# A change to a kernel

A Trainium2 kernel in raw Bass. Each change is traced through the code before it is run; then its result is given, and at the end why.

## The inputs

From the reference program:

~~~python
kernel_name = 'mk_early_fusion_d1_tok_img512_r4_66f2b7'
~~~

The reference program's inputs, by name, type and shape:

~~~text
x: float32 [32, 128, 50, 3]
txt: float32 [32, 128, 128]
L0_tok_W0: float32 [3, 64]
L0_tok_as0: float32 [4, 16]
L0_tok_ad0: float32 [4, 16]
L0_tok_bg0: float32 [64]
L0_tok_R0: float32 [3, 64]
L0_tok_g0: float32 [64]
L0_tok_b0: float32 [64]
L0_tok_W1: float32 [64, 128]
L0_tok_as1: float32 [4, 32]
L0_tok_ad1: float32 [4, 32]
L0_tok_bg1: float32 [128]
L0_tok_R1: float32 [64, 128]
L0_tok_g1: float32 [128]
L0_tok_b1: float32 [128]
L0_tok_W2: float32 [128, 64]
L0_tok_as2: float32 [4, 16]
L0_tok_ad2: float32 [4, 16]
L0_tok_bg2: float32 [64]
L0_tok_R2: float32 [128, 64]
L0_tok_g2: float32 [64]
L0_tok_b2: float32 [64]
L0_tok_fpW: float32 [3200, 128]
L0_tok_fpb: float32 [128]
L0_tok_fng: float32 [128]
L0_tok_fnb: float32 [128]
L0_tok_edge_index: int32 [2, 148]
L0_attn_w_k1: float32 [128, 128]
L0_attn_w_k2: float32 [128, 128]
L0_attn_w_v1: float32 [128, 128]
L0_attn_w_v2: float32 [128, 128]
L0_attn_w_q1: float32 [128, 128]
L0_attn_w_q2: float32 [128, 128]
L0_attn_conv_k_w: float32 [128, 1, 4]
L0_attn_conv_k_b: float32 [128]
L0_attn_conv_v_w: float32 [128, 1, 4]
L0_attn_conv_v_b: float32 [128]
L0_attn_conv_q_w: float32 [128, 1, 4]
L0_attn_conv_q_b: float32 [128]
L0_attn_gate_d_w: float32 [128, 128]
L0_attn_gate_d_b: float32 [128]
L0_attn_gate_lr_w: float32 [128, 128]
L0_attn_gate_lr_b: float32 [128]
L0_attn_gate_m_w: float32 [128, 128]
L0_attn_gate_m_b: float32 [128]
L0_attn_w_out: float32 [128, 128]
L0_attn_mem_w1: float32 [256, 128]
L0_attn_mem_w2: float32 [128, 256]
L0_attn_mom1: float32 [256, 128]
L0_attn_mom2: float32 [128, 256]
L0_ffn_router_w: float32 [8, 128]
L0_ffn_w1: float32 [8, 512, 128]
L0_ffn_b1: float32 [8, 512]
L0_ffn_w2: float32 [8, 128, 512]
L0_ffn_b2: float32 [8, 128]
~~~

## The kernel

This version passes the check below. Parts that the changes do not touch are left out, as marked.

~~~python
import math
import numpy as np
import concourse.bass as bass
from concourse import mybir
from contextlib import ExitStack
G, J, DIN = 4096, 50, 3
HEADS = 4
F0, F1, F2 = 64, 128, 64
P = 128
GH = 2
STEPS = G // (P * GH)
J_EDGES = 2 * (J - 1) + J
CJ = 4
NCH = (J + CJ - 1) // CJ
NCOL = CJ * P
# ... lines 16 to 18 left out
NG = (NCH + 3) // 4
NT0 = 4 * (NG - 1) + J - CJ * CJ * (NG - 1)
NT = [NT0, GH * NCH, NCH]
T0 = [0, NT0, NT0 + GH * NCH]
TASKS = NT0 + 3 * NCH
AGG = 3 * NCH
PAIRS = [(n + 1) // 2 for n in NT]
P0 = [0, PAIRS[0], PAIRS[0] + PAIRS[1]]
NPAIR = sum(PAIRS)
BATCHES = [(n + 3) // 4 for n in NT]
B0 = [0, BATCHES[0], BATCHES[0] + BATCHES[1]]
NBATCH = sum(BATCHES)
SQN = 6
TOK = GH * 2 * P
SQT = TASKS - (NT0 + 1) // 2
SQP = (NT0 + 1) // 2
E, FF = 8, 512
MT = FF // P
# ... lines 37 to 51 left out
def build(nc, A, out):
# ... lines 53 to 55 left out
    with ctx:
        def sb(name, shape, dt=fp32):
            return ctx.enter_context(nc.sbuf_tensor(name, shape, dt))
        def sem(name):
            return ctx.enter_context(nc.semaphore(name))
# ... lines 61 to 128 left out
        S = R[:, 0:NS12].rearrange("p (a j r) -> p a j r", a=GH, r=SW)
# ... lines 130 to 149 left out
        Xn = x2(y0 + 4096, TOK).rearrange("p (t d) -> p t d", d=P)
# ... lines 151 to 175 left out
        SQ = sb("SQ", [P, SQN, NCOL])
        EH = J_EDGES // 2
        EN = SQ[0:EH, 1, 0:4]
        HOT_S = SQ[0:EH, 0, 0:2 * J].rearrange("e (t j) -> e t j", t=2)
        HOT_D = SQ[0:EH, 0, 2 * J:2 * J + 2 * JP].rearrange("e (t j) -> e t j", t=2)
        CHAIN = SQ[0:J, 2, 0:J]
# ... lines 182 to 186 left out
        GK = SQ[:, 0, 2 * P:2 * P + JP]
        XJ = SQ[:, 1, 0:2 * P].rearrange("p (g n) -> p g n", g=GH)
        HG = SQ[:, 0, 0:2 * P].rearrange("p (g n) -> p g n", g=GH)
# ... lines 190 to 201 left out
        HN = sb("HN", [P, 4, P])
        Ho = sb("Ho", [P, 4, P])
        st = sb("st", [P, 4, 6])
        mv = sb("mv", [P, 4, 2])
        rs, rv, rt = sb("rs", [P, 4]), sb("rv", [P, 4]), sb("rt", [P, 4])
        XT2 = sb("XT2", [P, TOK])
        router = sb("router", [P, 4 * 32])
        LG, PB, top, gtmp = (router[:, k:k + 32].rearrange("p (t e) -> p t e", t=4) for k in range(0, 128, 32))
        mx4 = sb("mx4", [P, 4])
        den4 = sb("den4", [P, 4])
# ... lines 212 to 218 stand in the diff
        bA = [[bank[1], bank[2]], [bank[6], bank[7]]]
        bZ = [bank[3], bank[4]]
        bZ0 = [bank[6], bank[7], bank[3], bank[4]]
        bR = [banks[:, 1:3, :], banks[:, 6:8, :]]
        def score_copies(l, b):
            if b == 3:
# ... lines 225 to 244 left out
                return X1c[:, CJ * g:CJ * g + CJ, j * P:j * P + 2 * P]
            if l == 1:
                o = m * NCOL
                return X2[:, :, o:o + joints(m) * P]
            o, e = 2 * m * NCOL, min(2 * (m + 1) * NCOL, J * P)
            return X1[:, o:e]
# ... lines 251 to 256 stand in the diff
        c_early = sem("c_early")
        c_loaded = sem("c_loaded")
        raw_ok = sem("raw_ok")
        setup_ps = sem("setup_ps")
        setup_sb = sem("setup_sb")
        seeded = sem("seeded")
# ... lines 263 to 270 left out
        exp_ok = sem("exp_ok")
# ... lines 272 to 279 left out
        s_ok = sem("s_ok")
# ... lines 281 to 286 left out
        d_sb = sem("d_sb")
        t_ok = sem("t_ok")
# ... lines 289 to 291 left out
        v_ps = sem("v_ps")
        vw_sb = sem("vw_sb")
        vt_ps = sem("vt_ps")
# ... lines 295 to 304 left out
        xt_sb = sem("xt_sb")
# ... lines 306 to 322 left out
        nb_ps = sem("nb_ps")
        kn_ok = sem("kn_ok")
        mh_ps = sem("mh_ps")
        mh_sb = sem("mh_sb")
        rt_ps = sem("rt_ps")
# ... lines 328 to 333 stand in the diff
        gate_ok = sem("gate_ok")
        gt_ps = sem("gt_ps")
        gt_sb = sem("gt_sb")
        bo_ps = sem("bo_ps")
        hid_ps = sem("hid_ps")
        hid_sb = sem("hid_sb")
# ... lines 340 to 342 left out
        dve_link = sem("dve_link")
# ... lines 344 to 362 left out
        def _(sp):
            for primed in (g_use, y_ok, ho_ok, eo_ps, d_ps, acc_ok, hid_sb, t_ok, stored):
# ... lines 365 to 379 left out
            def store(t):
                sp.wait_ge(acc_ok, t * E + E + 1)
# ... lines 382 to 408 left out
        def _(pool):
# ... lines 410 to 425 left out
            def scores_0(w):
# ... lines 427 to 440 left out
                TT(dX0[:, :, 1:J, :].rearrange("p a j d -> p a (j d)"),
                   X0[:, :, 1:J, :].rearrange("p a j d -> p a (j d)"),
                   X0[:, :, 0:J - 1, :].rearrange("p a j d -> p a (j d)"), ALU.subtract)
# ... lines 444 to 455 left out
            def squares_0(s):
                for n in range(0, NT0, 2):
                    cols = task0(n)[2] * P
                    pool.wait_ge(zs_ok, s * TASKS + n + 1)
                    if n >= SQN:
                        pool.wait_ge(v_ps, s * NBATCH + (n - SQN) // 4 + 1)
# ... lines 462 to 468 stand in the diff
                        o = gh * JP * HEADS
                        last = TT(DD[:, sign, o:o + JP * HEADS].rearrange("p (q m h) -> p q m h", q=CJ, h=HEADS),
                                  own, other, ALU.subtract)
                last.then_inc(dd_ok, 1)
            def difference_1(s, c):
                n, o = joints(c) * P, c * NCOL
                pool.wait_ge(d_ps, s * AGG + (GH * (c - 1) + 1 if c >= 2 else 1))
                k = n if c + 1 < NCH else n - P
                last = TT(DX[:, c % 2, 0:k], X1[:, o + P:o + P + k], X1[:, o:o + k], ALU.subtract)
                if k < n:
                    last = TT(DX[:, c % 2, k:n], X1[:, o + k:o + n], X1[:, o + k:o + n], ALU.subtract)
                last.then_inc(dx_ok, 1)
            def take_behind(s, l, n):
                c, gh = task(l, n)
                k, cols, o = T0[l] - NT0 + n, joints(c) * P, c * NCOL
                pool.wait_ge(zt_ok, s * AGG + k + 1)
                dst = X2[:, gh, o:o + cols] if l == 1 else X1[:, o:o + cols]
                TT(dst, dst, TQ[:, k % 3, 0:cols], ALU.subtract).then_inc(zs_ok, 1)
            def layer_1(s):
# ... lines 488 to 492 left out
                for n in range(NT[1]):
# ... lines 494 to 503 left out
            def iteration(s, nxt):
# ... lines 505 to 510 left out
                for n in range(NT[2]):
# ... lines 512 to 540 left out
        def _(pe):
# ... lines 542 to 574 left out
            def neighbours_any(s, l):
                nt = NT[l]
# ... lines 577 to 634 left out
            def variance(s, l, i):
                base = T0[l]
                tasks = range(4 * i, min(4 * i + 4, NT[l]))
# ... lines 638 to 640 left out
                else:
                    pe.wait_ge(sq_ok, s * SQT + NT0 // 2 + base - NT0 + tasks[-1] + 1)
                for n in tasks:
                    q, cols = n % 4, width(l, n)
                    v = V1[:, VR - 1 - i:2 * VR - 1 - i] if l == 1 else V2[:, VR - 2 - 2 * i:2 * VR - 2 - 2 * i]
                    last = mm(bV[32 * q:32 * q + 32, 0:cols], v, SQ[:, n % SQN, 0:cols],
                              start=(i == 0), stop=(n + 4 >= NT[l]), skip_group_check=True)
                last.then_inc(v_ps, 1)
# ... lines 649 to 669 left out
            def spread_rstd(s, l, m):
                if m >= 2:
                    pe.wait_ge(u_ok, s * NPAIR + P0[l] + m - 1)
                for n in range(2 * m, min(2 * m + 2, NT[l])):
# ... lines 674 to 727 left out
            def scores_taken(s, l):
                pe.wait_ge(s_ok, s * 2 + l)
            def alpha_parts(s, l, warm):
                pe.wait_ge(exp_ok, s * 7 + 3 * l + 1)
# ... lines 732 to 751 left out
            def product_d(s, l, n):
                c, gh = task(l, n)
                k, cols = T0[l] - NT0 + n, joints(c) * P
                o = c * NCOL
                if k > 0:
                    pe.wait_ge(d_sb, s * AGG + k)
                if l == 1:
                    pe.wait_ge(dx_ok, s * NCH + c + 1)
                    mm(bD[:, 0:cols], W1[64 * gh:64 * gh + 64, :], DX[64 * gh:64 * gh + 64, c % 2, 0:cols],
                       start=True, stop=True).then_inc(d_ps, 1)
                else:
                    mm(bD[0:64, 0:cols], W2[:], X2[:, 0, o:o + cols], start=True, stop=True)
                    mm(bD[64:128, 0:cols], W2[:], X2[:, 1, o:o + cols], start=True, stop=True)\
                        .then_inc(d_ps, 1)
            def spread_alpha(s, l, n):
                c, gh = task(l, n)
                k, cols = T0[l] - NT0 + n, joints(c) * P
                if k >= 2:
                    pe.wait_ge(t_ok, s * AGG + k)
# ... lines 771 to 780 left out
            def own(s, l, n, chain):
                c, gh = task(l, n)
                k, cols = T0[l] + n, joints(c) * P
                o = c * NCOL
                z = bZ[k % 2]
                if chain:
                    if n >= 2:
                        pe.wait_ge(zt_ok, s * AGG + k - NT0 - 1)
                else:
                    pe.wait_ge(zs_ok, s * TASKS + k - 1)
                    if k - NT0 >= 2:
                        pe.wait_ge(sq_ok, s * SQT + NT0 // 2 + k - NT0 - 1)
# ... lines 793 to 799 left out
            def minus_mean(s, l, n):
                c, gh = task(l, n)
                k, cols = T0[l] + n, joints(c) * P
# ... lines 803 to 813 left out
            def plus_neighbours(s, l, n):
                c, gh = task(l, n)
                k, cols = T0[l] + n, joints(c) * P
                pe.wait_ge(t_ok, s * AGG + k - NT0 + 2)
                mm(bZ[k % 2][:, 0:cols], (C1 if l == 1 else C2)[:], TA[:, (k - NT0) % 2, 0:cols],
                   start=False, stop=True, skip_group_check=(l == 2)).then_inc(z_ps, 1)
            def graph_layer_any(s, l):
                for n in range(NT[l] + 1):
                    if n < NT[l]:
                        own(s, l, n, False)
                        plus_neighbours(s, l, n)
                    if n > 3 and n % 4 == 0 or n == NT[l]:
                        variance(s, l, (n - 1) // 4)
            def graph_layer(s, l, tail, moe):
                e = 0 if l == 1 else 4
                if l == 1:
                    product_d(s, l, 0)
                alphas_ready(s, l)
# ... lines 832 to 839 stand in the diff
                        if l == 1 and moe:
                            added(s - 2, 7)
                    own(s, l, n, True)
                    minus_mean(s, l, n)
                    if l == 1 and n == 5 and tail:
                        token_columns(s - 1, bank[5])
                    if l == 1 and n == 7 and tail:
                        token_logits(s - 1)
                    if l == 1 and n == 9 and tail:
                        pe.wait_ge(lgm_ok, s)
                        variance(s, l, 0)
# ... lines 851 to 862 stand in the diff
            def token_logits(t):
                pe.wait_ge(xt_sb, t * 2 + 2)
                for q in range(4):
                    last = mm(bank[5][:, 8 * q:8 * q + 8], XT2[:, q * P:q * P + P], rw[:], start=True, stop=True)
                last.then_inc(lg_ps, 1)
            def up(t, e, units=range(MT)):
                for m in units:
                    k = e * MT + m
                    if m >= 2 or e == 7:
                        pe.wait_ge(hid_sb, t * E * MT + k)
                    mm(hidden_bank(e, m), w1[:, k * P:k * P + P], XT2[:], start=True, stop=True).then_inc(hid_ps, 1)
            def down(t, e, units=range(MT)):
                b = bank[expert_bank(e)]
                for m in units:
                    k = e * MT + m
                    pe.wait_ge(hid_sb, t * E * MT + k + 2)
                    for q in range(4):
                        last = mm(b[:, q * P:q * P + P], HD[:, m, q * P:q * P + P], w2[:, k * P:k * P + P],
                                  start=(m == 0 and q == 0), stop=(m == MT - 1), skip_group_check=True)
                if MT - 1 in units:
                    last.then_inc(eo_ps, 1)
            def added(t, e):
                pe.wait_ge(acc_ok, t * E + e + 2)
            def hidden_done(t, e):
                pe.wait_ge(hid_sb, t * E * MT + e * MT + MT + 1)
            def gate_rows(t):
                pe.wait_ge(gate_ok, t + 1)
                for q in range(4):
                    last = nc.tensor.transpose(bank[5][0:E, q * P:q * P + P], gate[:, q, :], ident)
                last.then_inc(gt_ps, 1)
            def expert_bias(t):
                pe.wait_ge(gt_sb, t + 1)
                for q in range(4):
                    last = mm(bank[5][:, q * P:q * P + P], GT[0:E, q * P:q * P + P], b2, start=True, stop=True)
# ... lines 897 to 901 left out
            def window(w, main, tail, moe):
                t = w - 1
                if main:
                    pe.wait_ge(yt_sb, w * 4 + 4)
                    for n in range(NT0):
# ... lines 907 to 914 left out
                    variance(w, 0, BATCHES[0] - 1)
# ... lines 916 to 918 left out
                if tail:
                    pe.wait_ge(h_ok, t + 1)
                    columns_of(Xn, bank[1])
                    pe.wait_ge(xt_sb, t * 2 + 1)
# ... lines 923 to 954 left out
                if tail:
# ... lines 956 to 962 left out
                    for q in range(4):
                        last = mm(bank[0][:, q * P:q * P + P], rs[:, q:q + 1].to_broadcast([P, P]), ident,
# ... lines 965 to 999 left out
                if main and tail:
                    if moe:
                        pe.wait_ge(hid_sb, t * E * MT + 1)
# ... lines 1003 to 1013 left out
            def experts(t):
                pe.wait_ge(lgm_ok, t + 1)
                for e in range(E):
# ... lines 1017 to 1027 left out
            def iteration(s, tail, moe, nxt):
                t = s - 1
                graph_layer(s, 1, tail, moe)
# ... lines 1031 to 1056 left out
                product_d(s, 2, 0)
# ... lines 1058 to 1074 left out
                graph_layer(s, 2, tail, moe)
# ... lines 1076 to 1147 left out
        def _(act):
            A_ = nc.scalar.activation
            act.wait_ge(setup_ps, 1)
            A_(W0bd[:], bank[3][:, 0:P], ACT.Copy)
            A_(sel1[:].rearrange("p j f -> p (j f)"), sel1f[:], ACT.Copy)
            A_(sel2[:].rearrange("p j f -> p (j f)"), sel2f[:], ACT.Copy)
            for part in range(3):
                r = slice(VR * part, VR * part + VR)
                A_(oh[r, :], ident[r, r], ACT.Copy)
            A_(one[:], ones[:, 0:1], ACT.Copy)
            A_(identb[:], ident[:], ACT.Copy).then_inc(setup_sb, 1)
            def softmax_any(s, l):
                for again in range(2):
                    with act.Fori(0, J) as jp:
                        if l == 1 and again:
                            A_(XJ[:, 0, :], X1[:, bass.ds(jp * P, P)], ACT.Copy).then_inc(g_xj, 1)
                        if l == 2 and again:
                            A_(XJ, X2[:, :, bass.ds(jp * P, P)], ACT.Copy).then_inc(g_xj, 1)
                        act.wait_ge(ge_in, ((s * 3 + l) * 2 + again) * J + jp + 1)
                        A_(GW, GW, ACT.Exp).then_inc(ge_out, 1)
                        if l and again:
                            act.wait_ge(g_tp, (s * 2 + (l - 1)) * J + jp + 1)
                            for gh in range(GH):
                                A_(AT[:, 0, gh, :], bank[gh][0:AR, :].bitcast(bf16), ACT.Copy)
                            if l == 1:
                                A_(HG[:, 0, :], bank[6][:, 0:P], ACT.Copy)
                                A_(HG[:, 1, :], bank[7][:, 0:P], ACT.Copy).then_inc(g_at, 1)
                            else:
                                A_(HG[:, 0, :], bank[6][:, 0:P], ACT.Copy).then_inc(g_at, 1)
            def numerators(s, l, F):
                if l == 0:
                    act.wait_ge(f0_ok, s + 1)
                    A_(F[:].rearrange("p k n -> p (k n)"), F[:].rearrange("p k n -> p (k n)"), ACT.Exp)\
                        .then_inc(exp_ok, 1)
                else:
                    for k in range(3):
                        act.wait_ge(f_ok, s * 6 + 3 * (l - 1) + k + 1)
                        A_(F[:, k, :], F[:, k, :], ACT.Exp).then_inc(exp_ok, 1)
            def pose_columns(s, b):
                act.wait_ge(yt_ps, s * 4 + b + 1)
                n = min(4, NCH - 4 * b) * P
                A_(YT[:, 4 * b * P:4 * b * P + n], bank[5 if b % 2 else 0][:, 0:n], ACT.Copy).then_inc(yt_sb, 1)
            def take_0(s, n):
# ... lines 1191 to 1193 left out
                A_(out0(n), z, ACT.Copy).then_inc(zs_ok, 1)
                if n % 2:
                    if n >= SQN:
                        act.wait_ge(v_ps, s * NBATCH + (n - SQN) // 4 + 1)
                    A_(SQ[:, n % SQN, 0:cols], bZ0[n % 4][:, 0:cols], ACT.Square).then_inc(sq_ok, 1)
            def variance_out(s, l):
                act.wait_ge(v_ps, s * NBATCH + B0[l] + BATCHES[l])
                A_(VW, bV[:], ACT.Copy).then_inc(vw_sb, 1)
            def rstd_out(s, l):
                act.wait_ge(rg_ps, s * 3 + l + 1)
                A_(RP[:], bank[0][0:RR, 0:NCOL // 2].bitcast(bf16), ACT.Copy).then_inc(rp_ok, 1)
            def gelu(s, l, m):
                act.wait_ge(u_ok, s * NPAIR + P0[l] + m + 1)
                dst = pair_out(l, m)
                A_(dst, dst, ACT.Gelu, bias=v(f"b{l}"), scale=v(f"g{l}")).then_inc(x_ok, 1)
            def score_bank(s, l, b):
                act.wait_ge(sr_ps, s * 6 + 3 * l - 2 + b)
                A_(score_rows(l)[:, b, :], bank[(3, 4, 3)[b]][:], ACT.Copy).then_inc(sr_sb, 1)
            def scores_out(s, l, gates=None):
# ... lines 1213 to 1215 left out
                for b in (0, 2):
                    act.wait_ge(s_ps, s * 8 + 4 * l - 3 + b)
                    for dst, src in score_copies(l, b):
                        last = A_(dst, src, ACT.Copy)
                last.then_inc(s_sb, 1)
            def alphas_out(s, l):
                for k in range(4):
                    act.wait_ge(at_ps, s * 8 + 4 * (l - 1) + k + 1)
                    A_(AT[:, k // 2, k % 2, :], alpha_bank(l, k)[0:AR, :].bitcast(bf16), ACT.Copy).then_inc(at_act, 1)
            def mean_columns(s, l):
                act.wait_ge(mu_ps, s * 2 + l)
                for gh in range(GH):
                    t = slice(64 * gh, 64 * gh + MR)
                    last = A_(MB[l - 1][t, :], alpha_bank(l, 3)[t, 0:NCOL // 2].bitcast(bf16), ACT.Copy)
                last.then_inc(mu_sb, 1)
            def take_d(s, l, n):
                c, gh = task(l, n)
                k, cols = T0[l] - NT0 + n, joints(c) * P
                act.wait_ge(d_ps, s * AGG + k + 2)
                if l == 1:
                    if n >= 2:
                        act.wait_ge(t_ok, s * AGG + k)
                    o = P + c % 2 * NCOL
                    last = A_(DR[:, gh, o:o + cols], bD[:, 0:cols], ACT.Copy)
                    if c % 2:
                        last = A_(DR[:, gh, 0:P], bD[:, cols - P:cols], ACT.Copy)
                    last.then_inc(d_sb, 1)
                else:
                    if n >= 3:
                        act.wait_ge(t_ok, s * AGG + k - 1)
                    A_(HS[:, c % 3 * NCOL:c % 3 * NCOL + cols], bD[:, 0:cols], ACT.Copy).then_inc(d_sb, 1)
            def square_any(s, l, n):
                c, gh = task(l, n)
                k, cols = T0[l] + n, joints(c) * P
                act.wait_ge(z_ps, s * TASKS + k + 1)
                if n >= SQN:
                    act.wait_ge(v_ps, s * NBATCH + B0[l] + (n - SQN) // 4 + 1)
                bias = bgc[:, l - 1:l]
                o = c * NCOL
                dst = X2[:, gh, o:o + cols] if l == 1 else X1[:, o:o + cols]
                A_(dst, bZ[k % 2][:, 0:cols], ACT.Identity, bias=bias).then_inc(zs_ok, 1)
                A_(SQ[:, n % SQN, 0:cols], bZ[k % 2][:, 0:cols], ACT.Square, bias=bias).then_inc(sq_ok, 1)
            def square(s, l, n):
                c, gh = task(l, n)
                cols, o = joints(c) * P, c * NCOL
                act.wait_ge(zs_ok, s * TASKS + T0[l] + n + 1)
                if n >= SQN:
# ... lines 1263 to 1275 stand in the diff
                        token_columns(s - 1)
                    if l == 1 and n == 11 and tail:
# ... lines 1278 to 1286 stand in the diff
                    .then_inc(rexp_ok, 1)
# ... lines 1288 to 1293 stand in the diff
                    A_(HD[:, m, :], hidden_bank(e, m), ACT.Gelu, bias=vec[:, FB1 + k:FB1 + k + 1]).then_inc(hid_sb, 1)
            def gate_out(t):
                act.wait_ge(gt_ps, t + 1)
                A_(GT[0:E, :], bank[5][0:E, :], ACT.Copy).then_inc(gt_sb, 1)
            def key_squares(t):
                act.wait_ge(qd_ok, t + 1)
                A_(QS, QD, ACT.Square).then_inc(cs_ok, 1)
            def window(w, main, tail, moe):
                t = w - 1
                for n in range(NT0) if main else ():
# ... lines 1304 to 1308 left out
                if tail:
                    act.wait_ge(xt_ps, t * 2 + 1)
                    A_(XT, bank[1][:], ACT.Copy).then_inc(xt_sb, 1)
                    act.wait_ge(q1_ps, t + 1)
                    A_(QD, bank[2][:], ACT.Tanh, scale=0.5).then_inc(q1_th, 1)
                if moe:
                    hidden(t - 1, 5, (0, 1))
                if main:
                    rstd_out(w, 0)
                if tail:
                    act.wait_ge(q2_ps, t + 1)
                    A_(QC[:, :, 3:], bank[1][:].rearrange("p (b t) -> p b t", b=GH), ACT.Copy, scale=0.5)\
                        .then_inc(q2_sb, 1)
                if moe:
                    hidden(t - 1, 5, (2, 3))
                if tail:
                    act.wait_ge(cv_ok, t + 1)
                    A_(QS, QD, ACT.Tanh, scale=0.5).then_inc(qd_th, 1)
# ... lines 1327 to 1334 left out
                if moe and not main:
                    hidden(t - 1, 6)
                if main:
                    scores_out(w, 1)
                if tail:
                    for m in range(2):
                        act.wait_ge(mh_ps, t * 2 + m + 1)
                        A_(MH[:, m, :], bank[5 * m][:], ACT.Tanh, scale=0.5).then_inc(mh_th, 1)
                if moe and main:
                    hidden(t - 1, 6)
                if main and tail:
                    numerators(w, 1, Fb)
                if moe and main:
                    hidden(t - 1, 7, (0, 1))
                if tail:
                    act.wait_ge(rt_ps, t + 1)
                    A_(RT, bank[0][:], ACT.Copy, scale=0.5).then_inc(rt_sb, 1)
                if moe:
                    hidden(t - 1, 7, (2, 3) if main else range(MT))
# ... lines 1354 to 1359 stand in the diff
                for e in range(E):
                    if e == 2:
                        gate_out(t)
                    hidden(t, e)
            def iteration(s, moe, nxt):
# ... lines 1365 to 1375 stand in the diff
                    if moe and 1 <= m < 5:
                        hidden(t, 1, (m - 1,))
                    if m in (6, 10):
                        score_bank(s, 2, m // 10)
                scores_out(s, 2, t if moe else None)
                if moe:
                    hidden(t, 2)
                numerators(s, 2, Fb)
                if nxt:
                    numerators(s + 1, 0, F0b)
                if moe:
                    hidden(t, 3)
# ... lines 1388 to 1398 stand in the diff
                    if m >= 5 and nxt:
                        pose_columns(s + 1, m - 5)
                if nxt:
                    pose_columns(s + 1, 2)
                    pose_columns(s + 1, 3)
                    if moe:
                        act.wait_ge(eo_ps, t * E + 6)
                window(s + 1, nxt, True, moe)
            def step_any(s):
# ... lines 1408 to 1410 left out
                for l in (1, 2):
# ... lines 1412 to 1414 left out
                    for n in range(NT[l]):
# ... lines 1416 to 1439 left out
                experts(STEPS - 1)
            with act.If(graph != 0):
                softmax_any(0, 0)
                with act.Fori(0, STEPS) as s:
                    step_any(s)
# ... lines 1445 to 1451 stand in the diff
            raw_from = raw0s.rearrange("p (j g x k r) -> p j g x k r", j=CJ, g=GH, x=GH, k=CJ)
            raw_to = raw0.rearrange("p (g j x r) -> p g j x r", g=GH, j=CJ, x=GH)
            for j in range(CJ):
                last = nc.vector.tensor_copy(raw_to[:, :, j, :, :], raw_from[:, j, :, :, j, :])
            last.then_inc(raw_ok, 1)
            dve.wait_ge(en_ok, 1)
            for t in range(2):
                TS(HOT_S[:, t, :], iota[0:EH, 0:J], EN[:, t:t + 1], None, ALU.is_equal)
                last = TS(HOT_D[:, t, :], iota[0:EH, :], EN[:, 2 + t:3 + t], None, ALU.is_equal)
# ... lines 1461 to 1464 left out
            MW = SQ[:, 3, 0:8]
            MS = SQ[0:64 + MR, 3, 8:8 + NCH]
# ... lines 1467 to 1480 left out
            for gh in range(GH):
                r = slice(64 * gh, 64 * gh + 64)
                nc.vector.tensor_copy(A1[r, SW * gh:SW * gh + 8], bank[0][r, 32:40])
                TS(A1[r, SW * gh + 8:SW * gh + SW], MW[r, 0:4], 1.0 / F1, None, ALU.mult)
            nc.vector.tensor_copy(A2[:, 16:24], bank[0][:, 40:48])
            TS(A2[:, 24:28], MW[:, 4:8], 1.0 / F2, None, ALU.mult)
# ... lines 1487 to 1530 left out
            def exponents(l, Fb, Mx):
# ... lines 1532 to 1536 left out
                if l == 0:
                    TT(Fb[:], Fb[:], Mx[:].unsqueeze(1).to_broadcast([P, 3, N4]), ALU.subtract).then_inc(f0_ok, 1)
                else:
                    for k in range(3):
                        TT(Fb[:, k, :], Fb[:, k, :], Mx[:], ALU.subtract).then_inc(f_ok, 1)
            def alphas(s, l, Fb, Mx, Al, parts=range(3)):
                if 0 in parts:
                    if l:
                        dve.wait_ge(f_ok, s * 6 + 3 * l)
                        dve.wait_ge(exp_ok, s * 7 + 3 * l)
                    else:
                        dve.wait_ge(exp_ok, s * 7 + 1)
                    link(TT(Mx[:], Fb[:, 0, :], Fb[:, 1, :], ALU.add))
                    if l:
                        dve.wait_ge(exp_ok, s * 7 + 3 * l + 1)
# ... lines 1552 to 1560 left out
            def split_alphas(s, l):
                dve.wait_ge(dd_ok, s * 2 + l)
                alf, ref = Al.rearrange("p s n -> p (s n)"), Res.rearrange("p s n -> p (s n)")
                link(sets(lambda part, al, re: nc.vector.tensor_copy(part(0), al), 16, alf, ref))
                link(sets(lambda part, al, re: TT(re, al, part(0), ALU.subtract), 16, alf, ref))
                link(sets(lambda part, al, re: nc.vector.tensor_copy(part(1), re), 16, alf, ref))
                sets(lambda part, al, re: TT(part(2), re, part(1), ALU.subtract), 16, alf, ref).then_inc(parts_ok, 1)
            def means(s, l):
# ... lines 1569 to 1574 left out
                link(TT(rest, mu, PM[:, :, 0, :], ALU.subtract))
                link(nc.vector.tensor_copy(PM[:, :, 1, :], rest))
                TT(PM[:, :, 2, :], rest, PM[:, :, 1, :], ALU.subtract).then_inc(mu_ok, 1)
            def scores_out(s, l):
# ... lines 1579 to 1584 left out
                nc.vector.memset(S[:, :, J + 1:, :], 0.0).then_inc(s_ok, 1)
                dve.wait_ge(s_ok, s * 2 + l)
            def coordinates_0(gh, parts=range(4)):
# ... lines 1588 to 1598 left out
                if 1 in parts:
                    link(TT(Tc[:], Tc[:], Td[:], ALU.subtract))
# ... lines 1601 to 1613 left out
            def coordinates_by_parts(part):
                last = coordinates_0(1, (part,))
                if part == 3:
                    last.then_inc(y_ok, 1)
            def attend_any(s, l):
# ... lines 1619 to 1634 left out
                def scores(jp):
                    for gh in range(GH):
                        TT(per_gh(GW, gh), every_joint(Sl[:, gh, jp + 1, 0:4]), order(Sl[:, gh, 1:JP + 1, 4:8]), ALU.add)
                    TS(GK, CN[:, jp, :], 0.0, NEG, ALU.is_equal, ALU.mult)
# ... lines 1639 to 1644 left out
                def numerators(jp, again):
                    scores(jp)
                    TT(GW, GW, GM, ALU.subtract).then_inc(ge_in, 1)
# ... lines 1648 to 1662 left out
                TS(GD, GD, 0.5, None, ALU.max)
# ... lines 1664 to 1685 left out
                nt = NT[l]
# ... lines 1687 to 1696 left out
                for g in range(ng):
                    group(0, g, lambda dst, src, gh, k: TS(dst, src, -1.0, None, ALU.mult))
# ... lines 1699 to 1705 left out
                with dve.Fori(0, J) as jp:
# ... lines 1707 to 1709 left out
                    sets(lambda part, al, re: nc.vector.tensor_copy(part(0), al), 8, GW, GR)
                    dve.drain()
                    sets(lambda part, al, re: TT(re, al, part(0), ALU.subtract), 8, GW, GR)
                    dve.drain()
                    sets(lambda part, al, re: nc.vector.tensor_copy(part(1), re), 8, GW, GR)
                    dve.drain()
                    sets(lambda part, al, re: TT(part(2), re, part(1), ALU.subtract), 8, GW, GR).then_inc(g_parts, 1)
# ... lines 1717 to 1719 left out
            def rsqrt(y, v, t, done=None):
                root = math.sqrt(3 / 8)
                link(TS(y.bitcast(i32), v.bitcast(i32), -0.5, float(0x5f3759df), ALU.mult, ALU.add))
                link(STT(t, y, -0.5, v, ALU.mult, ALU.mult))
                link(TT(t, t, y, ALU.mult))
                link(STT(y, t, 1.5, y, ALU.add, ALU.mult))
                link(STT(t, y, root, v, ALU.mult, ALU.mult))
                link(TT(t, t, y, ALU.mult))
                link(STT(t, t, -1.25 / root, t, ALU.add, ALU.mult))
                ins = STT(y, t, 1.875, y, ALU.add, ALU.mult)
                if done is None:
                    link(ins)
                else:
                    ins.then_inc(done, 1)
            def neighbours_any(s, l, n):
                c, gh = task(l, n)
                k, cols = T0[l] - NT0 + n, joints(c) * P
                if k >= 2:
                    dve.wait_ge(z_ps, s * TASKS + NT0 + k - 1)
                o = c * NCOL
                dst = X2[:, gh, o:o + cols] if l == 1 else X1[:, o:o + cols]
                nc.vector.tensor_copy(TA[:, k % 2, 0:cols], dst).then_inc(t_ok, 1)
            def joint_differences(s, n):
                k, cols = T0[2] - NT0 + n, joints(n) * P
                o, h = P + n % 2 * NCOL, n % 3 * NCOL
                dve.wait_ge(t_ok, s * AGG + k + 1)
                dve.wait_ge(d_sb, s * AGG + T0[2] - NT0 + min(n + 2, NCH))
                if n == 0:
                    nc.vector.memset(DH[:, 0:P], 0.0)
                if n + 1 == NCH:
                    nc.vector.memset(DH[:, o + cols - P:o + cols], 0.0)
                    last = TT(DH[:, o:o + cols - P], HS[:, h + P:h + cols], HS[:, h:h + cols - P], ALU.subtract)
                else:
                    x = (h + NCOL) % (3 * NCOL)
                    if n % 2:
                        TT(DH[:, 0:P], HS[:, x:x + P], HS[:, h + cols - P:h + cols], ALU.subtract)
                    if x:
                        last = TT(DH[:, o:o + cols], HS[:, h + P:h + P + cols], HS[:, h:h + cols], ALU.subtract)
                    else:
                        TT(DH[:, o + cols - P:o + cols], HS[:, 0:P], HS[:, h + cols - P:h + cols], ALU.subtract)
                        last = TT(DH[:, o:o + cols - P], HS[:, h + P:h + cols], HS[:, h:h + cols - P], ALU.subtract)
                link(last)
            def neighbours(s, l, n):
# ... lines 1763 to 1769 stand in the diff
                    dve.wait_ge(d_sb, s * AGG + k + 1)
                    if c == 0:
                        link(nc.vector.memset(ring[:, 0:P], 0.0))
                dve.wait_ge(a_ps, s * AGG + k + 1)
                if k >= 3:
                    dve.wait_ge(zs_ok, s * TASKS + NT0 + k - 2)
                if s or k:
                    dve.wait_ge(zt_ok, s * AGG + k)
# ... lines 1778 to 1783 stand in the diff
                dst = X2[:, gh, o:o + cols] if l == 1 else X1[:, o:o + cols]
                STT(dst, bZ[(NT0 + k) % 2][:, 0:cols], bgc[:, l - 1:l], TQ[:, 3, 0:cols], ALU.add, ALU.add)\
                    .then_inc(zt_ok, 1)
            def rstd(s, l):
                dve.wait_ge(vt_ps, s * 3 + l + 1)
                link(TS(VB.rearrange("p (q a n) -> p q a n", q=CJ, a=4),
                        bank[0].rearrange("p (q a n) -> p q a n", q=CJ, a=4)[:, :, :, 0:VR // 4], EPS, None, ALU.add))
                rsqrt(RV, VB, RN)
                vp, rp = (x.rearrange("p (q n) -> p q n", q=CJ) for x in (VB, RV))
                link(nc.vector.tensor_copy(RG[:, :, 0, :], rp))
                link(TT(vp, rp, RG[:, :, 0, :], ALU.subtract))
                link(nc.vector.tensor_copy(RG[:, :, 1, :], vp))
                TT(RG[:, :, 2, :], vp, RG[:, :, 1, :], ALU.subtract).then_inc(rg_ok, 1)
                dve.wait_ge(zs_ok, s * TASKS + T0[l] + NT[l])
# ... lines 1798 to 1812 left out
            def stats(srcs):
                moments(srcs)
                inverse_std(len(srcs))
            def moments(srcs):
                n = len(srcs)
                for t, src in enumerate(srcs):
                    last = nc.vector.bn_stats(st[:, t, :], src)
                link(last)
                nc.vector.memset(carrier[:, 1:2], 0.0)
                for t in range(n):
# ... lines 1823 to 1830 stand in the diff
                def row(k):
                    return rows[:, k * P:k * P + P].unsqueeze(1).to_broadcast([P, GH, P])
                TT(Hf[:, 0, :], bank[3][:, 0:P], rows[:, 0:P], ALU.add)
                TT(Hf[:, 2, :], bank[4][:, 0:P], rows[:, 0:P], ALU.add).then_inc(hf_ok, 1)
                dve.wait_ge(hf_ok, t + 1)
                stats([Hf[:, 0, :], Hf[:, 2, :]])
                for gh in range(GH):
                    h = Hf[:, 2 * gh, :]
                    last = TS(h, h, mv[:, gh, 0:1], rs[:, gh:gh + 1], ALU.subtract, ALU.mult)
# ... lines 1840 to 1844 left out
                for k in range(4):
                    last = TS(Xn[:, k, :], Hf[:, k, :], mv[:, k, 0:1], rs[:, k:k + 1], ALU.subtract, ALU.mult)
# ... lines 1847 to 1850 left out
            def convolve(t):
# ... lines 1852 to 1854 left out
                link(TS(qd, QC[:, :, 3:3 + 2 * P], v("cw3"), v("cb"), ALU.mult, ALU.add))
# ... lines 1856 to 1863 left out
            def key_norms(t):
                dve.wait_ge(ss_ps, t + 1)
                link(TS(rv[:], bank[0][:, 0:4], 4e-24, None, ALU.max))
                rsqrt(rs[:], rv[:], rt[:], nr_ok)
# ... lines 1868 to 1870 left out
            def memory_silu(t):
                for m in range(2):
                    dve.wait_ge(mh_th, t * 2 + m + 1)
                    STT(MH[:, m, :], MH[:, m, :], 1.0, bank[5 * m][:], ALU.add, ALU.mult).then_inc(mh_sb, 1)
            def attention_out(t):
                dve.wait_ge(o_ps, t + 1)
# ... lines 1877 to 1886 stand in the diff
                link(nc.vector.tensor_reduce(mx4[:], lg3, mybir.AxisListType.X, ALU.max))
                TT(LG[:], lg3, mx4[:].unsqueeze(2).to_broadcast([P, 4, 8]), ALU.subtract).then_inc(lgm_ok, 1)
            def top_two(t, part):
                if part == 0:
                    dve.wait_ge(rexp_ok, t + 1)
                    link(nc.vector.tensor_reduce(den4[:], LG[:], mybir.AxisListType.X, ALU.add))
                    link(nc.vector.reciprocal(den4[:], den4[:]))
                    link(TT(PB[:], LG[:], den4[:].unsqueeze(2).to_broadcast([P, 4, 8]), ALU.mult))
                elif part == 1:
                    nc.vector.memset(carrier[:, 1:2], 0.0)
                    for k in range(4):
                        last = nc.vector.max(top[:, k, :], PB[:, k, :])
                    link(last)
                elif part == 2:
                    nc.vector.memset(carrier[:, 1:2], 0.0)
                    for k in range(4):
                        last = nc.vector.max_index(tix[:, k, :], top[:, k, :], PB[:, k, :])
                    link(last)
                elif part == 3:
                    link(nc.vector.tensor_copy(tif[:], tix[:]))
                    link(TT(mx4[:], top[:, :, 0], top[:, :, 1], ALU.add))
                    link(TS(mx4[:], mx4[:], 1e-9, None, ALU.add))
                elif part == 4:
                    link(nc.vector.reciprocal(mx4[:], mx4[:]))
                    link(TT(gw[:], top[:, :, 0:2], mx4[:].unsqueeze(2).to_broadcast([P, 4, 2]), ALU.mult))
                else:
                    i3 = iota8[:].rearrange("p (t e) -> p t e", t=4)
                    for k in range(2):
                        g = gate if k == 0 else gtmp
                        link(TT(g[:], i3, tif[:, :, k:k + 1].to_broadcast([P, 4, 8]), ALU.is_equal))
                        link(TT(g[:], g[:], gw[:, :, k:k + 1].to_broadcast([P, 4, 8]), ALU.mult))
                    TT(gate[:], gate[:], gtmp[:], ALU.add).then_inc(gate_ok, 1)
            def add_expert(t, e):
# ... lines 1920 to 1922 left out
                dve.wait_ge(eo_ps, t * E + e + 2)
                dve.wait_ge(acc_ok, t * E + e + 1)
                b = bank[expert_bank(e)]
                for k in range(4):
                    last = STT(Ho[:, k, :], b[:, k * P:k * P + P], gate[:, k, e:e + 1], (Ho if e else HN)[:, k, :],
                               ALU.mult, ALU.add)
                last.then_inc(acc_ok, 1)
            def add_bias(t):
                dve.wait_ge(acc_ok, t * E + 3)
# ... lines 1932 to 1934 left out
            def window(w, main, tail, moe):
# ... lines 1936 to 1965 left out
                    exponents(1, Fb, Mx)
                    alphas(w, 1, Fb, Mx, Al)
                    split_alphas(w, 1)
                    means(w, 1)
                if moe and main:
# ... lines 1971 to 1983 stand in the diff
                    logits(t)
            def iteration(s, moe, nxt):
# ... lines 1986 to 1997 stand in the diff
                    if moe and m == 1:
                        add_expert(t, 0)
                    if moe and m == 11:
                        add_expert(t, 1)
                if nxt:
# ... lines 2003 to 2015 left out
                for n in range(NT[2]):
# ... lines 2017 to 2029 left out
            def experts(t):
                for part in range(6):
                    top_two(t, part)
                for e in range(E):
# ... lines 2034 to 2036 left out
            def step_any(s):
                links[0] = 0
                start[0] = s * LINKS_ANY + FIRST_ANY
                window(s, True, False, False)
                for l in (1, 2):
# ... lines 2042 to 2044 left out
                    for n in range(NT[l]):
# ... lines 2046 to 2069 left out
            with dve.If(graph != 0):
# ... lines 2071 to 2074 left out
                with dve.Fori(0, STEPS) as s:
                    step_any(s)
                    assert links[0] == LINKS_ANY, links[0]
def _layout(i):
# ... lines 2079 to 2128 left out
    for part in range(3):
        for c in range(NCH):
            for g in range(GH):
                r1[VR * part + g * NCH + c, g * NCH + c] = 1.0
                r2[VR * part + g * NCH + c, c, F2 * g:F2 * g + F2] = 1.0
# ... lines 2134 to 2143 left out
    o["vec"] = np.concatenate([np.stack(cols, 1), n["b1"].reshape(E * MT, P).T], 1)
# ... lines 2145 to 2150 left out
    o["w1"] = n["w1"].transpose(2, 0, 1).reshape(P, E * FF)
    o["w2"] = n["w2"].transpose(2, 0, 1).reshape(MT, P, E, P).transpose(1, 2, 0, 3).reshape(P, E * FF)
# ... lines 2153 to 2168 left out
~~~

## The check

Each version is built for the chip and then run in the instruction-level simulator with its race detector on. The run must end, and the outputs must be finite and agree with the reference within bounds. A version can fail by a data race, a semaphore race, a deadlock, NaN or inf, wrong values, a read of memory that it has not written, or a refusal by the build. The simulator fills memory that was never written with NaN and refuses most reads of bytes that still belong to an earlier tile.

## Change 1, to the kernel above

~~~diff
--- before.py
+++ after.py
@@ -212,7 +212,7 @@
         tix = sb("tix", [P, 4, 8], u32)
         gw = sb("gw", [P, 4, 2])
         gate, tif = LG, PB
-        HD = SQ[:, 0:MT, :]
+        HD = SQ[:, 2:2 + MT, :]
         banks = ctx.enter_context(nc.psum_tensor("bank", [P, 8, NCOL], fp32))
         bank = [banks[:, i, :] for i in range(8)]
         bD, bV = bank[0], bank[5]
@@ -251,6 +251,8 @@
         def expert_bank(e):
             return (5, 5, 6, 7, 5, 5, 4, 3)[e]
         def hidden_bank(e, m):
+            if e in (0, 4):
+                return bank[(0, 2, 1, 2)[m]]
             return bank[{1: (0, 4), 3: (3, 4), 5: (6, 7)}.get(e, (1, 2))[m % 2]]
         def alpha_bank(l, k):
             return bank[(1, 2, 6, 7)[k] if l == 1 else (1, 2, 3, 4)[k]]
@@ -328,6 +330,8 @@
         rt_sb = sem("rt_sb")
         o_ps = sem("o_ps")
         ho_ok = sem("ho_ok")
+        an_ok = sem("an_ok")
+        hc_ok = sem("hc_ok")
         lg_ps = sem("lg_ps")
         lgm_ok = sem("lgm_ok")
         rexp_ok = sem("rexp_ok")
@@ -462,7 +466,7 @@
                     z = out0(n)
                     TT(SQ[:, n % SQN, 0:cols].rearrange("p (c t) -> p c t", t=P), z, z, ALU.mult).then_inc(sqp_ok, 1)
             def mean_differences(s, l):
-                pool.wait_ge(s_ok, s * 2 + l)
+                pool.wait_ge(exp_ok, s * 7 + 3 * l + 1)
                 for sign, to in enumerate((2, 0)):
                     for gh in range(GH):
                         own, other = (S[:, gh, k:k + JP, 8:12].rearrange("p (m q) h -> p q m h", q=CJ) for k in (1, to))
@@ -832,8 +836,11 @@
                 for n in range(NT[l]):
                     if l == 2 and n == 1 and tail:
                         added(s - 1, 3)
+                    early = l == 2 and n > 0
+                    if early and n + 1 < NT[l]:
+                        product_d(s, l, n + 1)
                     spread_alpha(s, l, n)
-                    if n + 1 < NT[l]:
+                    if not early and n + 1 < NT[l]:
                         product_d(s, l, n + 1)
                     if n == 0:
                         mean_rows(s, l)
@@ -851,12 +858,15 @@
                     elif n % 4 == 3 and n >= 7 and not (n == 7 and l == 1 and tail):
                         variance(s, l, n // 4 - 1)
                 if tail:
-                    pe.wait_ge(t_ok, s * AGG + T0[l] - NT0 + NT[l] + 1)
+                    pe.wait_ge(d_sb, s * AGG + T0[l] - NT0 + NT[l])
                     up(s - 1, e, (0,))
                 variance(s, l, BATCHES[l] - 2)
                 if tail:
+                    pe.wait_ge(t_ok, s * AGG + T0[l] - NT0 + NT[l] + 1)
                     up(s - 1, e, (1,))
                 variance(s, l, BATCHES[l] - 1)
+                if tail:
+                    pe.wait_ge(hid_sb, (s - 1) * E * MT + e * MT + 2)
             def token_columns(t, b):
                 pe.wait_ge(ho_ok, t + 2)
                 columns_of(Xn, b)
@@ -1263,13 +1273,17 @@
                     act.wait_ge(v_ps, s * NBATCH + B0[l] + (n - SQN) // 4 + 1)
                 z = X2[:, gh, o:o + cols] if l == 1 else X1[:, o:o + cols]
                 A_(SQ[:, n % SQN, 0:cols], z, ACT.Square).then_inc(sq_ok, 1)
-            def graph_layer(s, l, tail):
+            def graph_layer(s, l, tail, moe):
                 take_d(s, l, 0)
                 for n in range(NT[l] + 3):
                     if n + 1 < NT[l]:
                         take_d(s, l, n + 1)
                     if n == 0:
                         mean_columns(s, l)
+                    if l == 1 and n in (1, 2) and tail:
+                        attention_norm(s - 1, n - 1)
+                    if n == NT[l] + 2 and moe:
+                        hidden(s - 1, 0 if l == 1 else 4, (0,))
                     if n >= 3:
                         square(s, l, n - 3)
                     if l == 1 and n == 6 and tail:
@@ -1278,9 +1292,19 @@
                         token_weights(s - 1)
                     if l == 1 and n == 13:
                         A_(carrier[:, 2:3], mhalf[:], ACT.Gelu)
+            def attention_norm(t, part):
+                act.wait_ge(an_ok, t + 1)
+                if part == 1:
+                    act.wait_ge(hc_ok, t + 1)
+                for k in range(4):
+                    if part == 0:
+                        last = A_(Xn[:, k, :], HN[:, k, :], ACT.Identity, bias=mv[:, k, 0:1], scale=-1.0)
+                    else:
+                        last = A_(Xn[:, k, :], Xn[:, k, :], ACT.Copy, scale=rs[:, k:k + 1])
+                last.then_inc(ho_ok if part else hc_ok, 1)
             def token_columns(t):
                 act.wait_ge(xt_ps, t * 2 + 2)
-                A_(XT2[:], bank[5][:], ACT.Copy).then_inc(xt_sb, 1)
+                A_(XT2[:], bank[5][:], ACT.Copy, scale=-1.0).then_inc(xt_sb, 1)
             def token_weights(t):
                 act.wait_ge(lgm_ok, t + 1)
                 A_(LG[:].rearrange("p t e -> p (t e)"), LG[:].rearrange("p t e -> p (t e)"), ACT.Exp)\
@@ -1288,6 +1312,8 @@
             def hidden(t, e, units=range(MT)):
                 if 0 in units:
                     act.wait_ge(eo_ps, t * E + e + 1)
+                if units == (0,) and e in (0, 4):
+                    act.wait_ge(v_ps, (t + 1) * NBATCH + B0[2 if e else 1] + BATCHES[2 if e else 1] - 1)
                 for m in units:
                     k = e * MT + m
                     act.wait_ge(hid_ps, t * E * MT + k + 1)
@@ -1354,6 +1380,8 @@
                 if main and tail:
                     alphas_out(w, 1)
                 if tail and not main:
+                    attention_norm(t, 0)
+                    attention_norm(t, 1)
                     token_columns(t)
                     token_weights(t)
             def experts(t):
@@ -1365,11 +1393,11 @@
                 t = s - 1
                 if moe:
                     act.wait_ge(eo_ps, t * E + 1)
-                graph_layer(s, 1, moe)
+                graph_layer(s, 1, moe, moe)
                 variance_out(s, 1)
                 A_(carrier[:, 2:3], mhalf[:], ACT.Gelu)
                 if moe:
-                    hidden(t, 0)
+                    hidden(t, 0, (1, 2, 3))
                 rstd_out(s, 1)
                 for m in range(PAIRS[1]):
                     gelu(s, 1, m)
@@ -1388,11 +1416,11 @@
                 alphas_out(s, 2)
                 if moe:
                     act.wait_ge(eo_ps, t * E + 5)
-                graph_layer(s, 2, False)
+                graph_layer(s, 2, False, moe)
                 variance_out(s, 2)
                 A_(carrier[:, 2:3], mhalf[:], ACT.Gelu)
                 if moe:
-                    hidden(t, 4)
+                    hidden(t, 4, (1, 2, 3))
                 rstd_out(s, 2)
                 for m in range(PAIRS[2]):
                     gelu(s, 2, m)
@@ -1445,7 +1473,7 @@
         @block.vector
         def _(dve):
             TT, TS, STT = nc.vector.tensor_tensor, nc.vector.tensor_scalar, nc.vector.scalar_tensor_tensor
-            LINKS_ANY = 100
+            LINKS_ANY = 99
             links, start = [0], [0]
             dve.wait_ge(c_early, 16 * NEARLY)
             nc.vector.tensor_copy(EN, edges).then_inc(en_ok, 1)
@@ -1763,7 +1791,8 @@
                 c, gh = task(l, n)
                 k, cols = T0[l] - NT0 + n, joints(c) * P
                 if l == 2:
-                    joint_differences(s, n)
+                    if n == 0:
+                        joint_differences(s, 0)
                     ring = DH
                 else:
                     ring = DR[:, gh, :]
@@ -1778,6 +1807,8 @@
                 behind = ring[:, c % 2 * NCOL:c % 2 * NCOL + cols]
                 both = bass.AP(behind.tensor, behind.offset, [behind.ap[0], [P, 2], [1, cols]])
                 TT(TQ[:, k % 3:4:3 - k % 3, 0:cols], bR[k % 2][:, :, 0:cols], both, ALU.mult).then_inc(t_ok, 1)
+                if l == 2 and n + 1 < NT[l]:
+                    joint_differences(s, n + 1)
                 dve.wait_ge(t_ok, s * AGG + k + 2)
                 dve.wait_ge(z_ps, s * TASKS + NT0 + k + 1)
                 o = c * NCOL
@@ -1823,8 +1854,8 @@
                     last = nc.vector.bn_aggr(mv[:, t, :], st[:, t, :])
                 link(last)
                 link(TS(rv[:, 0:n], mv[:, 0:n, 1], EPS, None, ALU.add))
-            def inverse_std(n):
-                rsqrt(rs[:, 0:n], rv[:, 0:n], rt[:, 0:n])
+            def inverse_std(n, done=None):
+                rsqrt(rs[:, 0:n], rv[:, 0:n], rt[:, 0:n], done)
             def pose_token(t):
                 dve.wait_ge(fp_ps, t + 1)
                 pose = Hf[:].rearrange("p (g h) d -> p g h d", g=GH)[:, :, 0, :]
@@ -1877,10 +1908,6 @@
                 link(TT(HN[:].rearrange("p t d -> p (t d)"), bank[5][:], Hf[:].rearrange("p t d -> p (t d)"), ALU.add))
             def attention_moments(t):
                 moments([HN[:, k, :] for k in range(4)])
-            def attention_norm(t):
-                for k in range(4):
-                    last = TS(Xn[:, k, :], HN[:, k, :], mv[:, k, 0:1], rs[:, k:k + 1], ALU.subtract, ALU.mult)
-                last.then_inc(ho_ok, 1)
             def logits(t):
                 dve.wait_ge(lg_ps, t + 1)
                 lg3 = bank[5][:, 0:32].rearrange("p (t e) -> p t e", t=4)
@@ -1971,13 +1998,12 @@
                     add_expert(t - 1, 6)
                 if tail:
                     attention_out(t)
-                    attention_moments(t)
                 if moe and main:
                     add_expert(t - 1, 7)
                 if tail:
-                    inverse_std(4)
+                    attention_moments(t)
+                    inverse_std(4, an_ok)
                 if tail and not main:
-                    attention_norm(t)
                     if moe:
                         add_expert(t - 1, 6)
                         add_expert(t - 1, 7)
@@ -1986,12 +2012,11 @@
                 t = s - 1
                 for n in range(NT[1]):
                     neighbours(s, 1, n)
-                    if moe and n == 2:
-                        attention_norm(t)
                     if moe and n == 7:
                         logits(t)
-                    if moe and 12 <= n <= 22 and n % 2 == 0:
-                        top_two(t, (n - 12) // 2)
+                if moe:
+                    for part in range(6):
+                        top_two(t, part)
                 rstd(s, 1)
                 for m in range(PAIRS[1]):
                     normalise(s, 1, m)
~~~

### Trace

1. Hunks in order.
 - `HD` moves from SQ slots 0..3 to 2..5.
 - `hidden_bank` gives experts 0 and 4 banks 0, 2, 1, 2.
 - New semaphores `an_ok` and `hc_ok`.
 - Pool `mean_differences` waits on `exp_ok`, not `s_ok`.
 - PE layer 2 issues `product_d(n+1)` before `spread_alpha(n)` for n>0.
 - PE layer tail: `up` unit 0 behind `d_sb`, unit 1 behind `t_ok`, then a `hid_sb` wait.
 - ACT `graph_layer` gains `attention_norm` at n=1,2 and hidden unit 0 at n=NT+2. XT2 is copied with scale -1.
 - Hidden unit 0 of experts 0 and 4 waits on `v_ps`. The later calls take units 1..3.
 - The non-main ACT window runs `attention_norm`.
 - LINKS_ANY goes from 100 to 99.
 - DVE `joint_differences` runs one task ahead.
 - `inverse_std` takes `done`. DVE `attention_norm` goes, and `attention_moments` and `top_two` move.

2. Constants. J=50 and CJ=4 give NCH=13, NG=4, NT0=14, NT=[14,26,13], BATCHES=[4,7,4] and AGG=39. SP primes `t_ok`, `hid_sb`, `eo_ps`, `d_ps`, `acc_ok` and `ho_ok` (line 364), so their waits carry one extra. `d_sb` is not in that list.

3. Can HD in slots 2..5 hit live squares? At ACT n=NT+2 unit 0 writes slot 2. In layer 1 the last user of slot 2 is n=20, in batch 5; tasks 24 and 25 sit in slots 0 and 1. The wait `B0 + BATCHES - 1` means batches 0..5 are finished. In layer 2 slot 2 last held n=8 in batch 2, task 12 is in slot 0, and three batches are awaited. Units 1..3 (slots 3..5) follow `variance_out`, behind all batches. At layer starts, `eo_ps` at t*E+1 and t*E+5 says the earlier `down` has read HD.

 In layer 0, ACT waits for `eo_ps` t*E+6 (experts 0..4) before `window`. Pool's even squares wait for `zs_ok`, raised by ACT after that wait, so slot 4, which HD now uses, is covered too. Experts 5 to 7 write slots 2..5 later. The last batch of layer 0 uses slots 0 and 1, which old HD needed clear, so the new slots finish no later.

4. Bank 0 is bD. Can `up` unit 0 overwrite an unread product? `d_sb >= s*AGG + T0 - NT0 + NT` is every `take_d` of the layer. Unit 1 goes to bank 2, part of bR[0], and waits for `t_ok` one above the task total, which is all tasks with the prime. The new `hid_sb` wait at e*MT+2 is primed 1 plus unit 0, so ACT has read bank 0 before PE proceeds past the layer. Unit 2 in bank 1 waits for `hid_sb >= k`, that is unit 0 read; unit 3 reuses bank 2 after unit 1 is read. In `experts`, unit 0 of expert 4 meets bank 0 last used by expert 1, already drained by expert 3's waits.

5. Is there a cycle at the layer end? ACT's unit 0 stands before `square(NT-1)`. PE order is `up(0)`, variance BATCHES-2, `up(1)`, variance BATCHES-1, then the `hid_sb` wait. Variance 5 needs square 23, which ACT does at n=26, before n=28. For layer 2, variance 2 needs square 11 at n=14, before n=15. Unit 0 therefore gets both waits, then square 25 or 12 frees the last variance. The chain runs forward. `units == (0,)` for expert 1 does not meet `e in (0, 4)`, and `range(MT)` is not that tuple.

6. Attention norm. Part 0 writes `-HN + mean` with bias `mv`; part 1 multiplies by `rs`; XT2 is copied with -1, so the sign returns and XT2 holds (HN-mean)*rstd. Part 1 reads Xn after `hc_ok >= t+1`, raised by part 0, so the same-engine read is held. The operands are [P,1] per-partition values, which the Trainium skill on ScalarE allows for scale and bias. `an_ok` rides on the last rsqrt instruction; `mv` and HN were finished through links before it.

 The next DVE rewrite of `rs` and `mv` comes after `logits`, whose `lg_ps` follows `ho_ok`. PE at n=5 waits for `ho_ok` t+2; ACT raises it at n=2, needing only `take_d(3)`, whose `t_ok` is tasks 0 and 1. The earlier Xn reader, `columns_of` in the window, is behind `xt_ps`. The definition of y0 is left out.

7. LINKS_ANY: `rsqrt` with `done` does not call `link`. One `inverse_std(4, an_ok)` in a step's non-main tail window drops exactly one link, 100 to 99. The call in `step_any` is left out, but the size matches.

8. Does `exp_ok` cover S? Counts per step are 1, 3, 3, so 7s+3l+1 is all of layer l's numerators. They need `f_ok`, raised after DVE's `wait_ge(s_ok, s * 2 + l)` in `scores_out`, if `exponents` follows it as the layer needs. Numerators do not wait for `dd_ok`; only `split_alphas` does. No visible cycle arises.

9. `joint_differences(n+1)` after TT(n). It waits for `t_ok >= s*AGG + k + 2`, that is task n's product finished. With n+1 even it writes DH[128:640], which overlaps TT(n)'s read 512..1152; the wait closes it. With n+1 odd it writes 640..1152 and 0..128, whereas TT(n) read 0..640, also finished. `link(last)` orders it before TT(n+1). HS: `take_d(m)` waits for tasks through m-3, and both readers of that slot, joint m-3 and joint m-4, now run earlier than that.

10. Deadlock of step 9? Joint n+1 needs `take_d(n+2)`, so `product_d(n+2)` at PE trip n+1, now ahead of `spread_alpha`. Trip n before it uses own(n), with `zt_ok` through task n-2, already passed by DVE. For n=0, joint 1 needs `take_d(2)` and `product_d(2)` at trip 1. Middle n=6: `product_d(8)` at trip 7, own(6) needs task 4. Last: joint 12 at n=11 needs min(14,13)=13, so `product_d(12)` at trip 11, already issued. Loop variances need squares at most n-4; ACT reaches them before `take_d(n+2)`.

 One new edge remains. Trip 1 begins with `added(s - 1, 3)`, ahead of `product_d(2)`. If DVE's `add_expert(t, 3)` stands after `neighbours(s, 2, 0)`, DVE would wait for itself. Those DVE lines (2003 to 2029) are left out, and nothing printed puts it there. ACT's `eo_ps` t*E+5 before layer 2 shows expert 3's sum is ready before the loop.

11. `top_two` after the loop: printed PE layer 1 waits only for `lgm_ok`, and `gate_ok` is taken by `gate_rows`, outside `graph_layer`. DVE reaches `top_two` before `rstd`, with `rexp_ok` from ACT n=11. No wait is stranded.

12. Weighing. No printed line gives a race, a wrong value or a cycle. The riskiest new access is the early hidden unit 0 on SQ slot 2 and bank 0, closed by the `v_ps` wait and PE's `hid_sb` wait. The main residual risk is a deadlock through the unseen place of `add_expert(t, 3)`. The forecast is a pass.

Verdict before the run: it passes the check (chance of passing: 71 in 100).

### Result

The version passed the check. It also gave the right result on a Trainium2 chip.

## Why change 1 passed

A near version failed with a data race:

~~~text
PsumBankConflict: PSUM bank conflict (core 0): DVE READ(bank) and the earlier PE WRITE(bank) both use PSUM bank 0, partitions 0-31, and nothing orders them: the earlier instruction is PE instruction #1227 and engine DVE is only synchronized with PE instructions through #1226.
Prior Instruction I-4808 :  PE Matmult wait:S[hid_sb]>=2 out=[dt.float32@bank_set:[[4096, 128], [1, 512]]] in=[dt.float32@XT2_set:[[512, 128], [1, 512]], dt.float32@c_w1_set+256:[[4096, 128], [1, 128]]] start_tensor_calc=True stop_tensor_calc=True tile_size=(128, 128) tile_position=(0, 0)  update:S[hid_ps]++1
[cut]
~~~

From that version to this one:

~~~diff
--- before.py
+++ after.py
@@ -252,5 +252,7 @@
             return (5, 5, 6, 7, 5, 5, 4, 3)[e]
         def hidden_bank(e, m):
-            return bank[{0: (0, 2), 4: (0, 2), 1: (0, 4), 3: (3, 4), 5: (6, 7)}.get(e, (1, 2))[m % 2]]
+            if e in (0, 4):
+                return bank[(0, 2, 1, 2)[m]]
+            return bank[{1: (0, 4), 3: (3, 4), 5: (6, 7)}.get(e, (1, 2))[m % 2]]
         def alpha_bank(l, k):
             return bank[(1, 2, 6, 7)[k] if l == 1 else (1, 2, 3, 4)[k]]
~~~

The easiest place to break is bank 0 at the end of a graph layer. `up` puts unit 0 there. After the variances `rstd` reads it (`dve.wait_ge(vt_ps, ...)`, then `bank[0].rearrange(...)`), and `rstd_out` reads it again. The added `pe.wait_ge(hid_sb, (s - 1) * E * MT + e * MT + 2)` holds PE until ACT has taken unit 0. Units 2 and 3 then go to banks 1 and 2 by `bank[(0, 2, 1, 2)[m]]`, where the passing kernel already put them by `(1, 2)[m % 2]`.

The near version had `(0, 2)[m % 2]`, so unit 2 returned to bank 0. Its message names PE #1227 (I-4808): `c_w1_set+256` is k = 2, and `S[hid_sb]>=2` is unit 2's wait, the prime plus unit 0. That wait proves unit 0 read and says nothing of the DVE read of bank 0. The DVE reader is not named; likely it is `rstd`, synchronized with PE only through #1226. The message says nothing orders the pair.

For bank 1, the `t_ok` wait before unit 1 means every multiply from `bR` has finished. The deciding rule is the PSUM skill page's: two engines may not be in one bank and quadrant together, reads included. The near version on a chip: not run.

The trace in hindsight. Step 4 decided it, and its counts hold: `hid_sb >= k` is unit 0 read for unit 2. It showed unit 2 in bank 1 but never looked at DVE's read of `bank[0]` in `rstd`, likely the danger the near version met; so the real risk was closed only in part.

False in step 6: "needing only `take_d(3)`". ACT also waits for `mu_ps`, `an_ok` and `hc_ok` before raising `ho_ok`. False in step 11: "printed PE layer 1 waits only for `lgm_ok`". It also waits, among others, for `ho_ok`, `xt_sb` and `hid_sb`.

Steps 6, 7, 8 and 10 leaned on left-out lines. The pass settles step 10's doubt: the unseen place of `add_expert(t, 3)` made no deadlock in this run.

To carry over. When a matmul's output is moved to another PSUM bank, list every later reader of that bank on each engine, here DVE's `rstd` as well as ACT's `hidden`, and find the wait that orders each. A wait showing that the previous unit was read by ACT does not by itself order DVE's read of the bank.
